# A change to a kernel

A Trainium2 kernel in raw Bass. Each change is traced through the code before it is run; then its result is given, and at the end why.

## The inputs

From the reference program:

~~~python
kernel_name = 'mk_xattn_ffn_d1_seqx_r2_3bedf5'
~~~

The reference program's inputs, by name, type and shape:

~~~text
x: float32 [4, 2048, 512]
ctx_1024: float32 [4, 154, 512]
L0_xattn_Wq: float32 [512, 1024]
L0_xattn_Wkv: float32 [512, 2048]
L0_xattn_Wout: float32 [1024, 512]
L0_xattn_bout: float32 [512]
L0_ffn_w1: float32 [2048, 512]
L0_ffn_b1: float32 [2048]
L0_ffn_w2: float32 [512, 2048]
L0_ffn_b2: float32 [512]
L0_ffn_gamma: float32 [512]
L0_ffn_beta: float32 [512]
~~~

## The kernel

This version passes the check below.

~~~python
import concourse.bass as bass
from concourse import mybir
from contextlib import ExitStack
FP32 = mybir.dt.float32
BF16 = mybir.dt.bfloat16
I16 = mybir.dt.int16
ALU = mybir.AluOpType
ACT = mybir.ActivationFunctionType
AX = mybir.AxisListType
P = 128
B, S, D = 4, 2048, 512
HID = 2048
KV = 154
INNER = 1024
T = B * S // P
KD, KH, KI = D // P, HID // P, INNER // P
HALF = HID // 2
BODY = 8
TURNS = T // BODY
TAIL = KV - P
NB = B * (TAIL + 1)
WELEMS = HID * D
EPS = 1e-5
QMAX = 127.0
OFFSET = 2 ** 14
ROUND = 1.5 * 2 ** 23
MAGIC = ROUND + OFFSET
def block_program(nc, x, ctxT, wvT, wout, bout, w1T, b1, w2T, b2, gamma, beta, out, tail_rows):
    es = ExitStack()
    with es:
        def sb(name, shape, dt=FP32):
            return es.enter_context(nc.sbuf_tensor(name, shape, dt))
        def ps(name, shape, dt=FP32):
            return es.enter_context(nc.psum_tensor(name, shape, dt))
        def sem(name):
            return es.enter_context(nc.semaphore(name))
        w1q = sb("w1q", [P, KD, HID], BF16)
        w2q = sb("w2q", [P, KH, D], BF16)
        gamma_b = sb("gamma_b", [P, D])
        beta_b = sb("beta_b", [P, D])
        b2_b = sb("b2_b", [P, D])
        bout_b = sb("bout_b", [P, D])
        b1_b = sb("b1_b", [P, HID])
        attn = sb("attn", [P, 4 * B, D])
        ident = sb("ident", [P, P], BF16)
        x1 = sb("x1", [P, 8, D])
        xb = sb("xb", [P, 8, D])
        hx = sb("hx", [P, 4, D])
        xqT = sb("xqT", [P, 2, KD, P], BF16)
        hid = sb("hid", [P, 2, HID])
        hround = sb("hround", [P, 2, HID])
        hqT = sb("hqT", [P, 2, KH, P], BF16)
        y = sb("y", [P, 4, D])
        stat6 = sb("stat6", [P, 8, 6])
        mv = sb("mv", [P, 8, 2])
        var_e = sb("var_e", [P, 8])
        rstd = sb("rstd", [P, 8])
        xmax = sb("xmax", [P, 8])
        xstep = sb("xstep", [P, 8])
        xscale = sb("xscale", [P, 8])
        xdeq = sb("xdeq", [P, 8])
        hmax = sb("hmax", [P, 8])
        hstep = sb("hstep", [P, 8])
        hscale = sb("hscale", [P, 8])
        hdeq = sb("hdeq", [P, 8])
        neg_half = sb("neg_half", [P, 1])
        flat = xb[:, 2:8, :].rearrange("p r n -> p (r n)")
        ctx = flat[:, 0:KD * B * KV].rearrange("p (k n) -> p k n", k=KD)
        ctx_tail = flat[:, KD * B * KV:KD * (B * KV + NB)]\
            .rearrange("p (k n) -> p k n", k=KD)
        raw = sb("raw", [P, 2 * KI, D])
        wv_raw, wout_raw = raw[:, 0:KI, :], raw[:, KI:2 * KI, :]
        w2_raw = raw[:, :, :].rearrange("p k n -> p (k n)")
        w1_raw = [hid, hround]
        wvo = hqT[:, :, :, :].rearrange("p a k n -> p (a k n)").bitcast(FP32)\
            .rearrange("p (k n) -> p k n", k=KD)
        tail_out = y[0:NB, 0, :]
        pick_mean = y[0:NB, 1, 0:P]
        wpart = sb("wpart", [P, 2, 16])
        wsum = sb("wsum", [P, 2])
        wmean = sb("wmean", [P, 2])
        wscale = sb("wscale", [P, 2])
        ones = sb("ones", [P, P])
        p_ffn1 = ps("p_ffn1", [P, HID])
        p_hT = ps("p_hT", [P, KH, P], BF16)
        p_xT = ps("p_xT", [P, KD, 2 * P], BF16)
        p_y = ps("p_y", [P, D])
        p_mean = p_xT[:, :, :].rearrange("p k n -> p (k n)").bitcast(FP32)
        p_wsum = p_hT[:, :, :].rearrange("p k n -> p (k n)").bitcast(FP32)
        ins_loaded = [sem(f"ins_loaded{i}") for i in range(KI)]
        ctx_loaded = sem("ctx_loaded")
        w1_loaded = [sem(f"w1_loaded{k}") for k in range(2)]
        w2_loaded = [sem(f"w2_loaded{k}") for k in range(4)]
        vec_loaded = sem("vec_loaded")
        b1_loaded = sem("b1_loaded")
        ones_set, ident_set = sem("ones_set"), sem("ident_set")
        wvo_done, wvo_copied = sem("wvo_done"), sem("wvo_copied")
        ctx_means, tail_gathered = sem("ctx_means"), sem("tail_gathered")
        attn_done, attn_copied = sem("attn_done"), sem("attn_copied")
        mean_done, mean_copied = sem("mean_done"), sem("mean_copied")
        pick_set = sem("pick_set")
        tail_stored = sem("tail_stored")
        attn_spread = [sem(f"attn_spread{b}") for b in range(B)]
        wparts_done = [sem(f"wparts_done{j}") for j in range(2)]
        wsum_done = [sem(f"wsum_done{j}") for j in range(2)]
        wtotal_done = [sem(f"wtotal_done{j}") for j in range(2)]
        wmean_done = [sem(f"wmean_done{j}") for j in range(2)]
        wscale_done = [sem(f"wscale_done{j}") for j in range(2)]
        wround_done = [sem(f"wround_done{j}") for j in range(2)]
        wclip_done = [sem(f"wclip_done{j}") for j in range(2)]
        wround_dve = [sem(f"wround_dve{j}") for j in range(2)]
        wclip_dve = [sem(f"wclip_dve{j}") for j in range(2)]
        wq_ready = [sem(f"wq_ready{j}") for j in range(2)]
        x_loaded = [sem(f"x_loaded{r}") for r in range(8)]
        x1_ready, xb_ready = sem("x1_ready"), sem("xb_ready")
        bn_done, stats_ready = sem("bn_done"), sem("stats_ready")
        var_e_done, rstd_ready = sem("var_e_done"), sem("rstd_ready")
        xstd_done, xgamma_done, xnormed = sem("xstd_done"), sem("xgamma_done"), sem("xnormed")
        xmax_done, xstep_done, xscale_ready = sem("xmax_done"), sem("xstep_done"), sem("xscale_ready")
        xdeq_ready, xround_done = sem("xdeq_ready"), sem("xround_done")
        xT_done, xqT_ready = sem("xT_done"), sem("xqT_ready")
        ffn1_done, bias_done, gelu_done = sem("ffn1_done"), sem("bias_done"), sem("gelu_done")
        hmax_done, hstep_done, hscale_ready = sem("hmax_done"), sem("hstep_done"), sem("hscale_ready")
        hdeq_ready, hround_done = sem("hdeq_ready"), sem("hround_done")
        hT_done, hqT_ready = sem("hT_done"), sem("hqT_ready")
        ffn2_done, y_ready = sem("ffn2_done"), sem("y_ready")
        y_stored = [sem(f"y_stored{r}") for r in range(4)]
        def col(t, c):
            return t[:, c % 8:c % 8 + 1]
        def live(i, c, ahead):
            return not isinstance(i, int) or 0 <= BODY * i + c + ahead < T
        def run(eng, step, before=None):
            for c in range(BODY):
                if before and c in before:
                    before[c]()
                step(0, c)
            with eng.Fori(1, TURNS - 1) as i:
                for c in range(BODY):
                    step(i, c)
            for c in range(BODY):
                step(TURNS - 1, c)
            for c in range(3):
                step(TURNS, c)
        def w_piece(j, n):
            return w1_raw[n // 2][:, n % 2, :] if j == 0 else w2_raw[:, n * HID:(n + 1) * HID]
        def wq_piece(j, n):
            return w1q[:, n, :] if j == 0 else w2q[:, 4 * n:4 * n + 4, :].rearrange("p k n -> p (k n)")
        block = es.enter_context(nc.Block())
        @block.sync
        def _(sp):
            def load_x(t):
                sp.dma_start(x1[:, t, :], x[t * P:(t + 1) * P, :]).then_inc(x_loaded[t], 16)
            for k in range(KI):
                sp.dma_start(wv_raw[:, k, :], wvT[k * P:(k + 1) * P, :]).then_inc(ins_loaded[k], 16)
            sp.dma_start(bout_b[:, :], bout.partition_broadcast(P)).then_inc(vec_loaded, 16)
            for k in range(2):
                for h in range(2):
                    sp.dma_start(w1_raw[k][:, h, :], w1T[(2 * k + h) * P:(2 * k + h + 1) * P, :])\
                        .then_inc(w1_loaded[k], 16)
            for v, t in ((gamma_b, gamma), (beta_b, beta), (b2_b, b2)):
                sp.dma_start(v[:, :], t.partition_broadcast(P)).then_inc(vec_loaded, 16)
            for t in range(6):
                load_x(t)
            def load_w2(k):
                sp.dma_start(raw[:, 4 * k:4 * k + 4, :],
                             w2T[k * 4 * P:(k + 1) * 4 * P, :].rearrange("(k p) n -> p k n", p=P))\
                    .then_inc(w2_loaded[k], 16)
            def spread_tail(b):
                mean = tail_rows[B * TAIL + b, :]
                sp.dma_start(attn[0:TAIL, 4 * b + 1, :], tail_rows[b * TAIL:(b + 1) * TAIL, :])\
                    .then_inc(attn_spread[b], 16)
                sp.dma_start(attn[TAIL:P, 4 * b + 1, :], mean.partition_broadcast(P - TAIL))\
                    .then_inc(attn_spread[b], 16)
                for r in ((2, 3) if b else (3,)):
                    sp.dma_start(attn[:, 4 * b + r, :], mean.partition_broadcast(P))\
                        .then_inc(attn_spread[b], 16)
            sp.wait_ge(wvo_done, 4)
            load_w2(0)
            load_w2(1)
            sp.wait_ge(attn_copied, 1)
            sp.dma_start(tail_rows, tail_out).then_inc(tail_stored, 16)
            load_w2(2)
            sp.wait_ge(tail_stored, 16)
            spread_tail(0)
            load_w2(3)
            load_x(6)
            load_x(7)
            sp.dma_start(b1_b[:, :], b1.partition_broadcast(P)).then_inc(b1_loaded, 16)
            for b in range(1, B):
                spread_tail(b)
            def step(i, c):
                s = BODY * i + c
                if live(i, c, 8):
                    sp.wait_ge(xb_ready, s + 1)
                    sp.dma_start(x1[:, c, :], x[bass.ds((s + 8) * P, P), :]).then_inc(x_loaded[c], 16)
                if live(i, c, -3):
                    sp.wait_ge(y_ready, s - 2)
                    sp.dma_start(out[bass.ds((s - 3) * P, P), :], y[:, (c - 3) % 4, :])\
                        .then_inc(y_stored[(c - 3) % 4], 16)
            run(sp, step)
            for r in range(4):
                sp.wait_ge(y_stored[r], 16 * (T // 4))
        @block.gpsimd
        def _(pool):
            pool.memset(ones[:, :], 1.0).then_inc(ones_set, 1)
            pool.memset(neg_half[:, :], -0.5).then_inc(ones_set, 1)
            pool.memset(ident[:, :], 0.0).then_inc(ident_set, 1)
            pool.wait_ge(ident_set, 1)
            pool.affine_select(out=ident[:, :], in_=ident[:, :], compare_op=ALU.not_equal, fill=1.0,
                               base=0, pattern=[[-1, P]], channel_multiplier=1).then_inc(ident_set, 1)
            pool.memset(pick_mean, 0.0).then_inc(pick_set, 1)
            pool.wait_ge(pick_set, 1)
            pool.affine_select(out=pick_mean, in_=pick_mean, compare_op=ALU.not_equal, fill=1.0,
                               base=-(B * TAIL), pattern=[[0, P]], channel_multiplier=1).then_inc(pick_set, 1)
            def add_attention(i, c):
                tok, r = (i, c + 2) if c + 2 < BODY else (i + 1, c + 2 - BODY)
                if isinstance(tok, int):
                    tok = tok % TURNS
                at = 2 * tok + r if r < 2 else 4 * (tok // 2) + 2
                if isinstance(tok, int):
                    a = attn[:, at, :]
                else:
                    a = attn[:, bass.ds(at, 1), :].rearrange("p a n -> p (a n)")
                pool.tensor_tensor(x1[:, c, :], x1[:, c, :], a, ALU.add).then_inc(x1_ready, 1)
            def factor(t, c):
                pool.tensor_scalar(col(var_e, c), mv[:, c % 8, 1:2], 1.0 + EPS, EPS * EPS,
                                   ALU.mult, ALU.add).then_inc(var_e_done, 1)
                pool.wait_ge(var_e_done, t + 1)
                pool.tensor_tensor(col(rstd, c), col(var_e, c), neg_half[:, :], ALU.pow)\
                    .then_inc(rstd_ready, 1)
            def affine(t, c):
                h = hx[:, c % 4, :]
                pool.wait_ge(xstd_done, t + 1)
                pool.tensor_tensor(h, h, gamma_b[:, :], ALU.mult).then_inc(xgamma_done, 1)
                pool.wait_ge(xgamma_done, t + 1)
                pool.tensor_tensor(h, h, beta_b[:, :], ALU.add).then_inc(xnormed, 1)
            def round_h(t, c):
                pool.wait_ge(xscale_ready, t + 1)
                pool.tensor_tensor(col(xdeq, c), col(xstep, c), wmean[:, 0:1], ALU.mult)\
                    .then_inc(xdeq_ready, 1)
                h = hx[:, c % 4, :]
                pool.tensor_scalar(h, h, col(xscale, c), MAGIC, ALU.mult, ALU.add)\
                    .then_inc(xround_done, 1)
            def add_b2(t, c, slot_used):
                pool.wait_ge(xstd_done, t + 1)
                if slot_used:
                    pool.wait_ge(y_ready, t - 7)
                pool.tensor_tensor(xb[:, c % 8, :], x1[:, c % 8, :], b2_b[:, :], ALU.add)\
                    .then_inc(xb_ready, 1)
            def first_sum(t):
                pool.wait_ge(x_loaded[t], 16)
                add_attention(0, t)
            def first_factor(t):
                pool.wait_ge(stats_ready, t + 1)
                factor(t, t)
            pool.wait_ge(ones_set, 2)
            pool.wait_ge(mean_copied, 1)
            first_sum(0)
            first_sum(1)
            first_factor(0)
            pool.wait_ge(vec_loaded, 64)
            affine(0, 0)
            first_factor(1)
            pool.wait_ge(wmean_done[0], 1)
            round_h(0, 0)
            affine(1, 1)
            first_sum(2)
            round_h(1, 1)
            first_sum(3)
            first_factor(2)
            affine(2, 2)
            first_sum(4)
            first_factor(3)
            add_b2(0, 0, False)
            first_sum(5)
            add_b2(1, 1, False)
            def step(i, c):
                s = BODY * i + c
                if live(i, c, 1) and live(i, c, -1):
                    round_h(s + 1, c + 1)
                n, r = i + (c + 6) // BODY, (c + 6) % BODY
                if live(i, c, -2):
                    pool.wait_ge(hstep_done, s - 1)
                    if not live(i, c, -3):
                        pool.wait_ge(wmean_done[1], 1)
                if live(i, c, 6):
                    pool.wait_ge(x_loaded[r], 16 * (n + 1))
                if live(i, c, 4):
                    pool.wait_ge(stats_ready, s + 5)
                if live(i, c, -2):
                    pool.tensor_tensor(col(hdeq, c - 2), col(hstep, c - 2), wmean[:, 1:2], ALU.mult)\
                        .then_inc(hdeq_ready, 1)
                if live(i, c, 6):
                    add_attention(n, r)
                if live(i, c, 4):
                    factor(s + 4, c + 4)
                if live(i, c, 2):
                    add_b2(s + 2, c + 2, live(i, c, -6))
                if live(i, c, 3):
                    affine(s + 3, c + 3)
            def rest_of_attention():
                pool.wait_ge(attn_copied, 1 + B)
                for b in range(B):
                    pool.wait_ge(attn_spread[b], 64 if b else 48)
            before = {0: lambda: pool.wait_ge(attn_copied, 1 + B),
                      1: rest_of_attention}
            run(pool, step, before)
        @block.scalar
        def _(act):
            for k in range(KI):
                act.dma_start(wout_raw[:, k, :], wout[k * P:(k + 1) * P, :]).then_inc(ins_loaded[k], 16)
            act.dma_start(ctx[:, :, :], ctxT.rearrange("(k p) n -> p k n", p=P)).then_inc(ctx_loaded, 16)
            for m in range(KD):
                act.wait_ge(wvo_done, m + 1)
                nc.scalar.activation(wvo[:, m, :], p_ffn1[:, m * D:(m + 1) * D], ACT.Copy)\
                    .then_inc(wvo_copied, 1)
            def round_weights(j):
                act.wait_ge(wscale_done[j], 1)
                for n in range(2):
                    w = w_piece(j, n)
                    nc.scalar.activation(w, w, ACT.Copy, scale=wscale[:, j:j + 1], bias=ROUND)\
                        .then_inc(wround_done[j], 1)
            def put_out(j, n):
                act.wait_ge(wclip_done[j], n + 1)
                nc.scalar.activation(wq_piece(j, n), w_piece(j, n), ACT.Copy, bias=-ROUND)\
                    .then_inc(wq_ready[j], 1)
            def evac_x(t, c):
                act.wait_ge(xT_done, t + 1)
                nc.scalar.activation(xqT[:, c % 2, :, :], p_xT[:, :, 0:P].bitcast(I16),
                                     ACT.Copy, bias=-float(OFFSET)).then_inc(xqT_ready, 1)
            round_weights(0)
            put_out(0, 0)
            act.wait_ge(mean_done, 1)
            nc.scalar.activation(attn[:, 2, :], p_mean, ACT.Copy).then_inc(mean_copied, 1)
            put_out(0, 1)
            for n in range(8):
                if n % 2 == 0:
                    act.wait_ge(w2_loaded[n // 2], 16)
                if n >= 1:
                    act.wait_ge(wparts_done[1], n)
                nc.scalar.activation(y[:, 2:4, :], raw[:, 2 * n:2 * n + 2, :], ACT.Abs,
                                     accum_out=wpart[:, 1, n:n + 1]).then_inc(wparts_done[1], 1)
                if n == 6:
                    evac_x(0, 0)
            round_weights(1)
            def step(i, c):
                s = BODY * i + c
                if live(i, c, -2):
                    for h in range(2):
                        act.wait_ge(hT_done, 2 * (s - 2) + h + 1)
                        if h == 0 and live(i, c, -4):
                            act.wait_ge(ffn2_done, s - 3)
                        nc.scalar.activation(hqT[:, c % 2, 8 * h:8 * h + 8, :],
                                             p_hT[:, 8 * h:8 * h + 8, :].bitcast(I16),
                                             ACT.Copy, bias=-float(OFFSET)).then_inc(hqT_ready, 1)
                if live(i, c, -1):
                    act.wait_ge(hscale_ready, s)
                    if live(i, c, -3):
                        act.wait_ge(hT_done, 2 * (s - 2))
                    nc.scalar.activation(hround[:, (c - 1) % 2, :], hid[:, (c - 1) % 2, :], ACT.Copy,
                                         scale=col(hscale, c - 1), bias=MAGIC).then_inc(hround_done, 1)
                if live(i, c, 0):
                    act.wait_ge(bias_done, 2 * s + 1)
                    g = hid[:, c % 2, 0:HALF]
                    nc.scalar.activation(g, g, ACT.Gelu).then_inc(gelu_done, 1)
                if live(i, c, 1):
                    if live(i, c, -1):
                        act.wait_ge(ffn1_done, 2 * s)
                    evac_x(s + 1, c + 1)
                if live(i, c, 0):
                    act.wait_ge(bias_done, 2 * s + 2)
                    g = hid[:, c % 2, HALF:HID]
                    nc.scalar.activation(g, g, ACT.Gelu).then_inc(gelu_done, 1)
            def finish_w2():
                for n in range(2):
                    put_out(1, n)
            run(act, step, {1: finish_w2})
        @block.vector
        def _(dve):
            dve.wait_ge(ctx_loaded, 16)
            for b in range(B):
                nc.vector.tensor_reduce(ctx_tail[:, :, B * TAIL + b], ctx[:, :, b * KV:(b + 1) * KV], AX.X, ALU.add)\
                    .then_inc(ctx_means, 1)
                nc.vector.tensor_copy(ctx_tail[:, :, b * TAIL:(b + 1) * TAIL],
                                      ctx[:, :, b * KV + P:(b + 1) * KV]).then_inc(tail_gathered, 1)
            dve.wait_ge(ctx_means, B)
            nc.vector.tensor_scalar(ctx_tail[:, :, B * TAIL:NB], ctx_tail[:, :, B * TAIL:NB],
                                    1.0 / KV, None, ALU.mult).then_inc(tail_gathered, 1)
            def mean(j, parts):
                dve.wait_ge(wparts_done[j], parts)
                nc.vector.tensor_reduce(wsum[:, j:j + 1], wpart[:, j, 0:parts], AX.X, ALU.add)\
                    .then_inc(wsum_done[j], 1)
                dve.wait_ge(wtotal_done[j], 1)
                nc.vector.tensor_scalar(wmean[:, j:j + 1], p_wsum[:, j * D:j * D + 1], 1.0 / WELEMS, EPS,
                                        ALU.mult, ALU.max).then_inc(wmean_done[j], 1)
                dve.wait_ge(wmean_done[j], 1)
                nc.vector.reciprocal(wscale[:, j:j + 1], wmean[:, j:j + 1]).then_inc(wscale_done[j], 1)
            def round_weights(j):
                dve.wait_ge(wscale_done[j], 1)
                for n in (2, 3):
                    w = w_piece(j, n)
                    nc.vector.tensor_scalar(w, w, wscale[:, j:j + 1], ROUND, ALU.mult, ALU.add)\
                        .then_inc(wround_dve[j], 1)
            def clip(j, n):
                if n < 2:
                    dve.wait_ge(wround_done[j], n + 1)
                else:
                    dve.wait_ge(wround_dve[j], n - 1)
                w = w_piece(j, n)
                nc.vector.tensor_scalar(w, w, ROUND - 1.0, ROUND + 1.0, ALU.max, ALU.min)\
                    .then_inc(wclip_done[j] if n < 2 else wclip_dve[j], 1)
            def put_out(j, n):
                dve.wait_ge(wclip_dve[j], n - 1)
                nc.vector.tensor_scalar(wq_piece(j, n), w_piece(j, n), -ROUND, None, ALU.add)\
                    .then_inc(wq_ready[j], 1)
            for k in range(2):
                dve.wait_ge(w1_loaded[k], 32)
                nc.vector.tensor_reduce(wpart[:, 0, 8 * k:8 * k + 8],
                                        w1_raw[k][:, :, :].rearrange("p h (a n) -> p (h a) n", n=D),
                                        AX.X, ALU.add, apply_absolute_value=True).then_inc(wparts_done[0], 8)
            mean(0, 16)
            round_weights(0)
            clip(0, 0)
            dve.wait_ge(vec_loaded, 16)
            dve.wait_ge(attn_done, 1)
            nc.vector.tensor_tensor(tail_out, p_y[0:NB, :], bout_b[0:NB, :], ALU.add).then_inc(attn_copied, 1)
            def attn_rows(b):
                dve.wait_ge(attn_done, b + 2)
                nc.vector.tensor_tensor(attn[:, 4 * b, :], p_ffn1[:, b * D:(b + 1) * D], bout_b[:, :], ALU.add)\
                    .then_inc(attn_copied, 1)
            def standardise(t, c):
                nc.vector.tensor_scalar(hx[:, c % 4, :], x1[:, c % 8, :],
                                        mv[:, c % 8, 0:1], col(rstd, c),
                                        ALU.subtract, ALU.mult).then_inc(xstd_done, 1)
            def h_max(t, c):
                dve.wait_ge(xnormed, t + 1)
                nc.vector.tensor_reduce(col(xmax, c), hx[:, c % 4, :], AX.X, ALU.max,
                                        apply_absolute_value=True).then_inc(xmax_done, 1)
            def h_step(t, c):
                dve.wait_ge(xmax_done, t + 1)
                nc.vector.tensor_scalar(col(xstep, c), col(xmax, c), EPS, 1.0 / QMAX,
                                        ALU.max, ALU.mult).then_inc(xstep_done, 1)
            def statistics(t, c):
                dve.wait_ge(x1_ready, t + 1)
                nc.vector.bn_stats(stat6[:, c % 8, :], x1[:, c % 8, :]).then_inc(bn_done, 1)
            def first_stats(t):
                statistics(t, t)
                dve.wait_ge(bn_done, t + 1)
                nc.vector.bn_aggr(mv[:, t, :], stat6[:, t, :]).then_inc(stats_ready, 1)
            def first_standardise(t):
                dve.wait_ge(rstd_ready, t + 1)
                standardise(t, t)
            def first_scale(t):
                h_max(t, t)
                h_step(t, t)
                dve.wait_ge(xstep_done, t + 1)
                nc.vector.reciprocal(col(xscale, t), col(xstep, t)).then_inc(xscale_ready, 1)
            clip(0, 1)
            clip(0, 2)
            attn_rows(0)
            first_stats(0)
            clip(0, 3)
            first_stats(1)
            first_standardise(0)
            put_out(0, 2)
            attn_rows(1)
            first_standardise(1)
            first_scale(0)
            put_out(0, 3)
            attn_rows(2)
            first_stats(2)
            first_scale(1)
            first_standardise(2)
            attn_rows(3)
            mean(1, 8)
            first_stats(3)
            first_stats(4)
            round_weights(1)
            dve.wait_ge(b1_loaded, 16)
            def finish_w2():
                for n in range(4):
                    clip(1, n)
                for n in (2, 3):
                    put_out(1, n)
            def bias(i, c, s, h):
                dve.wait_ge(ffn1_done, 2 * s + h + 1)
                nc.vector.scalar_tensor_tensor(hid[:, c % 2, h * HALF:(h + 1) * HALF],
                                               p_ffn1[:, h * HALF:(h + 1) * HALF], col(xdeq, c),
                                               b1_b[:, h * HALF:(h + 1) * HALF], ALU.mult, ALU.add)\
                    .then_inc(bias_done, 1)
            def step(i, c):
                s = BODY * i + c
                if live(i, c, 3):
                    dve.wait_ge(rstd_ready, s + 4)
                    if live(i, c, -1):
                        dve.wait_ge(xT_done, s)
                    standardise(s + 3, c + 3)
                if live(i, c, -3):
                    dve.wait_ge(ffn2_done, s - 2)
                    dve.wait_ge(hdeq_ready, s - 2)
                    dve.wait_ge(xb_ready, s - 2)
                    if live(i, c, -7):
                        dve.wait_ge(y_stored[(c - 3) % 4], 16 * (2 * i + (c - 3) // 4))
                    nc.vector.scalar_tensor_tensor(y[:, (c - 3) % 4, :], p_y[:, :], col(hdeq, c - 3),
                                                   xb[:, (c - 3) % 8, :], ALU.mult, ALU.add)\
                        .then_inc(y_ready, 1)
                if live(i, c, -1):
                    dve.wait_ge(gelu_done, 2 * s)
                    nc.vector.tensor_reduce(col(hmax, c - 1), hid[:, (c - 1) % 2, :], AX.X, ALU.max,
                                            apply_absolute_value=True).then_inc(hmax_done, 1)
                if live(i, c, -1):
                    dve.wait_ge(hmax_done, s)
                    nc.vector.tensor_scalar(col(hstep, c - 1), col(hmax, c - 1), EPS, 1.0 / QMAX,
                                            ALU.max, ALU.mult).then_inc(hstep_done, 1)
                    dve.wait_ge(hstep_done, s)
                    nc.vector.reciprocal(col(hscale, c - 1), col(hstep, c - 1)).then_inc(hscale_ready, 1)
                if live(i, c, 0):
                    dve.wait_ge(xdeq_ready, s + 1)
                    if live(i, c, -2):
                        dve.wait_ge(hround_done, s - 1)
                    bias(i, c, s, 0)
                if live(i, c, 2):
                    h_max(s + 2, c + 2)
                if live(i, c, 5):
                    statistics(s + 5, c + 5)
                if live(i, c, 2):
                    h_step(s + 2, c + 2)
                if live(i, c, 0):
                    bias(i, c, s, 1)
                if live(i, c, 2):
                    dve.wait_ge(xstep_done, s + 3)
                    if live(i, c, 5):
                        dve.wait_ge(bn_done, s + 6)
                    nc.vector.reciprocal(col(xscale, c + 2), col(xstep, c + 2)).then_inc(xscale_ready, 1)
                if live(i, c, 5):
                    nc.vector.bn_aggr(mv[:, (c + 5) % 8, :], stat6[:, (c + 5) % 8, :]).then_inc(stats_ready, 1)
            run(dve, step, {1: finish_w2})
        @block.tensor
        def _(pe):
            for k in range(KI):
                pe.wait_ge(ins_loaded[k], 32)
                for m in range(KD):
                    mm = nc.tensor.matmul(p_ffn1[:, m * D:(m + 1) * D], wv_raw[:, k, m * P:(m + 1) * P],
                                          wout_raw[:, k, :], start=(k == 0), stop=(k == KI - 1))
                    if k == KI - 1:
                        mm.then_inc(wvo_done, 1)
            pe.wait_ge(ones_set, 1)
            pe.wait_ge(wsum_done[0], 1)
            nc.tensor.matmul(p_wsum[:, 0:1], ones[:, :], wsum[:, 0:1], start=True, stop=True)\
                .then_inc(wtotal_done[0], 1)
            pe.wait_ge(tail_gathered, B + 1)
            for k in range(KD):
                pe.wait_ge(wvo_copied, k + 1)
                mm = nc.tensor.matmul(p_y[0:NB, :], ctx_tail[:, k, :], wvo[:, k, :],
                                      start=(k == 0), stop=(k == KD - 1))
            mm.then_inc(attn_done, 1)
            for b in range(B):
                for k in range(KD):
                    mm = nc.tensor.matmul(p_ffn1[:, b * D:(b + 1) * D], ctx[:, k, b * KV:b * KV + P],
                                          wvo[:, k, :], start=(k == 0), stop=(k == KD - 1))
                    if b == 0 and k == 1:
                        pe.wait_ge(pick_set, 2)
                        pe.wait_ge(attn_copied, 1)
                        nc.tensor.matmul(p_mean, pick_mean, tail_out, start=True, stop=True)\
                            .then_inc(mean_done, 1)
                mm.then_inc(attn_done, 1)
            pe.wait_ge(ident_set, 2)
            def transpose_h(t, c):
                pe.wait_ge(xround_done, t + 1)
                low = hx[:, c % 4, :].bitcast(BF16).rearrange("p (n two) -> p n two", two=2)[:, :, 0]
                for k in range(KD):
                    tr = nc.tensor.transpose(p_xT[:, k, 0:P], low[:, k * P:(k + 1) * P], ident[:, :])
                tr.then_inc(xT_done, 1)
            transpose_h(0, 0)
            pe.wait_ge(wsum_done[1], 1)
            nc.tensor.matmul(p_wsum[:, D:D + 1], ones[:, :], wsum[:, 1:2], start=True, stop=True)\
                .then_inc(wtotal_done[1], 1)
            def step(i, c):
                s = BODY * i + c
                if live(i, c, -2):
                    pe.wait_ge(hround_done, s - 1)
                    if not live(i, c, -3):
                        pe.wait_ge(wmean_done[1], 1)
                    else:
                        pe.wait_ge(hqT_ready, 2 * (s - 2))
                    low = hround[:, c % 2, :].bitcast(BF16).rearrange("p (n two) -> p n two", two=2)[:, :, 0]
                    for k in range(KH):
                        tr = nc.tensor.transpose(p_hT[:, k, :], low[:, k * P:(k + 1) * P], ident[:, :])
                        if k % 8 == 7:
                            tr.then_inc(hT_done, 1)
                if live(i, c, 0):
                    if not live(i, c, -1):
                        pe.wait_ge(wq_ready[0], KD)
                    pe.wait_ge(xqT_ready, s + 1)
                    for n in range(4):
                        if not live(i, c, -1):
                            pe.wait_ge(attn_copied, 2 + n)
                        if n % 2 == 0 and live(i, c, -1):
                            pe.wait_ge(bias_done, 2 * (s - 1) + n // 2 + 1)
                        for k in range(KD):
                            mm = nc.tensor.matmul(p_ffn1[:, n * D:(n + 1) * D], xqT[:, c % 2, k, :],
                                                  w1q[:, k, n * D:(n + 1) * D], start=(k == 0), stop=(k == KD - 1))
                        if n % 2 == 1:
                            mm.then_inc(ffn1_done, 1)
                if live(i, c, 1):
                    pe.wait_ge(xqT_ready, s + 1)
                    transpose_h(s + 1, c + 1)
                if live(i, c, -2):
                    if not live(i, c, -3):
                        pe.wait_ge(wq_ready[1], 4)
                    else:
                        pe.wait_ge(y_ready, s - 2)
                    for k in range(KH):
                        if k % 8 == 0:
                            pe.wait_ge(hqT_ready, 2 * (s - 2) + k // 8 + 1)
                        mm = nc.tensor.matmul(p_y[:, :], hqT[:, c % 2, k, :], w2q[:, k, :],
                                              start=(k == 0), stop=(k == KH - 1))
                    mm.then_inc(ffn2_done, 1)
            run(pe, step)
def kernel(x, ctx_1024, L0_xattn_Wq, L0_xattn_Wkv, L0_xattn_Wout, L0_xattn_bout,
           L0_ffn_w1, L0_ffn_b1, L0_ffn_w2, L0_ffn_b2, L0_ffn_gamma, L0_ffn_beta):
    import numpy as np
    import concourse.bacc as bacc
    from concourse.bass_utils import run_bass_kernel_spmd
    f = np.ascontiguousarray
    ctx = np.asarray(ctx_1024)
    arrays = {
        "x": f(np.roll(np.asarray(x).reshape(B * S, D), -2 * P, axis=0)),
        "ctxT": f(ctx.reshape(B * KV, D).T),
        "wvT": f(np.asarray(L0_xattn_Wkv)[:, INNER:].T),
        "wout": f(np.asarray(L0_xattn_Wout)),
        "bout": f(np.asarray(L0_xattn_bout)),
        "w1T": f(np.asarray(L0_ffn_w1).T),
        "b1": f(np.asarray(L0_ffn_b1)),
        "w2T": f(np.asarray(L0_ffn_w2).T),
        "b2": f(np.asarray(L0_ffn_b2)),
        "gamma": f(np.asarray(L0_ffn_gamma)),
        "beta": f(np.asarray(L0_ffn_beta)),
    }
    nc = bacc.Bacc("TRN2", target_bir_lowering=False, num_devices=1)
    args = {n: nc.dram_tensor(n, a.shape, mybir.dt.from_np(a.dtype), kind="ExternalInput").ap()
            for n, a in arrays.items()}
    out = nc.dram_tensor("out", (B * S, D), FP32, kind="ExternalOutput").ap()
    tail_rows = nc.dram_tensor("tail_rows", (NB, D), FP32, kind="Internal").ap()
    block_program(nc, out=out, tail_rows=tail_rows, **args)
    r = run_bass_kernel_spmd(nc, [arrays], core_ids=[0])
    return np.roll(np.asarray(r.results[0]["out"]), 2 * P, axis=0).reshape(B, S, D)
~~~

## The check

Each version is built for the chip and then run in the instruction-level simulator with its race detector on. The run must end, and the outputs must be finite and agree with the reference within bounds. A version can fail by a data race, a semaphore race, a deadlock, NaN or inf, wrong values, a read of memory that it has not written, or a refusal by the build. The simulator fills memory that was never written with NaN and refuses most reads of bytes that still belong to an earlier tile. The race detector takes semaphore waits and drains, with what follows from them, as order. Queue order serves between TensorE's matmuls and transposes, except in the row-tile case below; on another engine it does not order a compute instruction's write after an earlier compute instruction's read, whatever the distance. It also counts as data races, when nothing orders them, two engines on one PSUM bank and 32-partition quadrant, reads included; two matmuls from different row tiles of one tiling mode into one bank and quadrant; and two Pool instructions in which different Q7 cores both read or both write the same 16 partitions, the cores being counted from each operand's start partition. A wait on an engine's compute instruction covers its earlier compute instructions. Most reads of SBUF or PSUM bytes last written under another tensor's name are refused, padding included.

## Change 1, to the kernel above

~~~diff
--- before.py
+++ after.py
@@ -106,10 +106,8 @@
         wtotal_done = [sem(f"wtotal_done{j}") for j in range(2)]
         wmean_done = [sem(f"wmean_done{j}") for j in range(2)]
         wscale_done = [sem(f"wscale_done{j}") for j in range(2)]
-        wround_done = [sem(f"wround_done{j}") for j in range(2)]
-        wclip_done = [sem(f"wclip_done{j}") for j in range(2)]
+        wround_act = [sem(f"wround_act{j}") for j in range(2)]
         wround_dve = [sem(f"wround_dve{j}") for j in range(2)]
-        wclip_dve = [sem(f"wclip_dve{j}") for j in range(2)]
         wq_ready = [sem(f"wq_ready{j}") for j in range(2)]
         x_loaded = [sem(f"x_loaded{r}") for r in range(8)]
         x1_ready, xb_ready = sem("x1_ready"), sem("xb_ready")
@@ -129,10 +127,8 @@
             return t[:, c % 8:c % 8 + 1]
         def live(i, c, ahead):
             return not isinstance(i, int) or 0 <= BODY * i + c + ahead < T
-        def run(eng, step, before=None):
-            for c in range(BODY):
-                if before and c in before:
-                    before[c]()
+        def run(eng, step, first=0):
+            for c in range(first, BODY):
                 step(0, c)
             with eng.Fori(1, TURNS - 1) as i:
                 for c in range(BODY):
@@ -175,17 +171,15 @@
                     sp.dma_start(attn[:, 4 * b + r, :], mean.partition_broadcast(P))\
                         .then_inc(attn_spread[b], 16)
             sp.wait_ge(wvo_done, 4)
-            load_w2(0)
-            load_w2(1)
+            for k in range(4):
+                load_w2(k)
+            sp.dma_start(b1_b[:, :], b1.partition_broadcast(P)).then_inc(b1_loaded, 16)
             sp.wait_ge(attn_copied, 1)
             sp.dma_start(tail_rows, tail_out).then_inc(tail_stored, 16)
-            load_w2(2)
             sp.wait_ge(tail_stored, 16)
             spread_tail(0)
-            load_w2(3)
             load_x(6)
             load_x(7)
-            sp.dma_start(b1_b[:, :], b1.partition_broadcast(P)).then_inc(b1_loaded, 16)
             for b in range(1, B):
                 spread_tail(b)
             def step(i, c):
@@ -241,6 +235,9 @@
                 h = hx[:, c % 4, :]
                 pool.tensor_scalar(h, h, col(xscale, c), MAGIC, ALU.mult, ALU.add)\
                     .then_inc(xround_done, 1)
+            def hidden_deq(t, c):
+                pool.tensor_tensor(col(hdeq, c), col(hstep, c), wmean[:, 1:2], ALU.mult)\
+                    .then_inc(hdeq_ready, 1)
             def add_b2(t, c, slot_used):
                 pool.wait_ge(xstd_done, t + 1)
                 if slot_used:
@@ -263,48 +260,50 @@
             first_factor(1)
             pool.wait_ge(wmean_done[0], 1)
             round_h(0, 0)
-            affine(1, 1)
             first_sum(2)
             round_h(1, 1)
             first_sum(3)
             first_factor(2)
-            affine(2, 2)
             first_sum(4)
+            round_h(2, 2)
             first_factor(3)
+            first_sum(5)
+            first_factor(4)
+            round_h(3, 3)
+            pool.wait_ge(wmean_done[1], 1)
+            pool.wait_ge(hstep_done, 1)
+            hidden_deq(0, 0)
+            affine(4, 4)
+            first_sum(6)
+            first_factor(5)
             add_b2(0, 0, False)
-            first_sum(5)
             add_b2(1, 1, False)
+            pool.wait_ge(attn_copied, 1 + B)
+            for b in range(B):
+                pool.wait_ge(attn_spread[b], 64 if b else 48)
+            first_sum(7)
             def step(i, c):
                 s = BODY * i + c
-                if live(i, c, 1) and live(i, c, -1):
+                if live(i, c, 1) and live(i, c, -3):
                     round_h(s + 1, c + 1)
                 n, r = i + (c + 6) // BODY, (c + 6) % BODY
-                if live(i, c, -2):
+                if live(i, c, -2) and live(i, c, -3):
                     pool.wait_ge(hstep_done, s - 1)
-                    if not live(i, c, -3):
-                        pool.wait_ge(wmean_done[1], 1)
                 if live(i, c, 6):
                     pool.wait_ge(x_loaded[r], 16 * (n + 1))
                 if live(i, c, 4):
                     pool.wait_ge(stats_ready, s + 5)
-                if live(i, c, -2):
-                    pool.tensor_tensor(col(hdeq, c - 2), col(hstep, c - 2), wmean[:, 1:2], ALU.mult)\
-                        .then_inc(hdeq_ready, 1)
+                if live(i, c, -2) and live(i, c, -3):
+                    hidden_deq(s - 2, c - 2)
                 if live(i, c, 6):
                     add_attention(n, r)
                 if live(i, c, 4):
                     factor(s + 4, c + 4)
-                if live(i, c, 2):
-                    add_b2(s + 2, c + 2, live(i, c, -6))
+                if live(i, c, 0):
+                    add_b2(s, c, live(i, c, -8))
                 if live(i, c, 3):
                     affine(s + 3, c + 3)
-            def rest_of_attention():
-                pool.wait_ge(attn_copied, 1 + B)
-                for b in range(B):
-                    pool.wait_ge(attn_spread[b], 64 if b else 48)
-            before = {0: lambda: pool.wait_ge(attn_copied, 1 + B),
-                      1: rest_of_attention}
-            run(pool, step, before)
+            run(pool, step, 2)
         @block.scalar
         def _(act):
             for k in range(KI):
@@ -314,25 +313,18 @@
                 act.wait_ge(wvo_done, m + 1)
                 nc.scalar.activation(wvo[:, m, :], p_ffn1[:, m * D:(m + 1) * D], ACT.Copy)\
                     .then_inc(wvo_copied, 1)
-            def round_weights(j):
+            def round_weights(j, n):
                 act.wait_ge(wscale_done[j], 1)
-                for n in range(2):
-                    w = w_piece(j, n)
-                    nc.scalar.activation(w, w, ACT.Copy, scale=wscale[:, j:j + 1], bias=ROUND)\
-                        .then_inc(wround_done[j], 1)
-            def put_out(j, n):
-                act.wait_ge(wclip_done[j], n + 1)
-                nc.scalar.activation(wq_piece(j, n), w_piece(j, n), ACT.Copy, bias=-ROUND)\
-                    .then_inc(wq_ready[j], 1)
+                nc.scalar.activation(wq_piece(j, n).bitcast(I16), w_piece(j, n), ACT.Copy,
+                                     scale=wscale[:, j:j + 1]).then_inc(wround_act[j], 1)
             def evac_x(t, c):
                 act.wait_ge(xT_done, t + 1)
                 nc.scalar.activation(xqT[:, c % 2, :, :], p_xT[:, :, 0:P].bitcast(I16),
                                      ACT.Copy, bias=-float(OFFSET)).then_inc(xqT_ready, 1)
-            round_weights(0)
-            put_out(0, 0)
+            round_weights(0, 0)
+            round_weights(0, 1)
             act.wait_ge(mean_done, 1)
             nc.scalar.activation(attn[:, 2, :], p_mean, ACT.Copy).then_inc(mean_copied, 1)
-            put_out(0, 1)
             for n in range(8):
                 if n % 2 == 0:
                     act.wait_ge(w2_loaded[n // 2], 16)
@@ -342,7 +334,8 @@
                                      accum_out=wpart[:, 1, n:n + 1]).then_inc(wparts_done[1], 1)
                 if n == 6:
                     evac_x(0, 0)
-            round_weights(1)
+            round_weights(1, 0)
+            round_weights(1, 1)
             def step(i, c):
                 s = BODY * i + c
                 if live(i, c, -2):
@@ -371,10 +364,7 @@
                     act.wait_ge(bias_done, 2 * s + 2)
                     g = hid[:, c % 2, HALF:HID]
                     nc.scalar.activation(g, g, ACT.Gelu).then_inc(gelu_done, 1)
-            def finish_w2():
-                for n in range(2):
-                    put_out(1, n)
-            run(act, step, {1: finish_w2})
+            run(act, step)
         @block.vector
         def _(dve):
             dve.wait_ge(ctx_loaded, 16)
@@ -395,23 +385,16 @@
                                         ALU.mult, ALU.max).then_inc(wmean_done[j], 1)
                 dve.wait_ge(wmean_done[j], 1)
                 nc.vector.reciprocal(wscale[:, j:j + 1], wmean[:, j:j + 1]).then_inc(wscale_done[j], 1)
-            def round_weights(j):
+            def round_weights(j, n):
                 dve.wait_ge(wscale_done[j], 1)
-                for n in (2, 3):
-                    w = w_piece(j, n)
-                    nc.vector.tensor_scalar(w, w, wscale[:, j:j + 1], ROUND, ALU.mult, ALU.add)\
-                        .then_inc(wround_dve[j], 1)
+                nc.vector.tensor_scalar(wq_piece(j, n).bitcast(I16), w_piece(j, n), wscale[:, j:j + 1], None,
+                                        ALU.mult).then_inc(wround_dve[j], 1)
             def clip(j, n):
                 if n < 2:
-                    dve.wait_ge(wround_done[j], n + 1)
+                    dve.wait_ge(wround_act[j], n + 1)
                 else:
                     dve.wait_ge(wround_dve[j], n - 1)
-                w = w_piece(j, n)
-                nc.vector.tensor_scalar(w, w, ROUND - 1.0, ROUND + 1.0, ALU.max, ALU.min)\
-                    .then_inc(wclip_done[j] if n < 2 else wclip_dve[j], 1)
-            def put_out(j, n):
-                dve.wait_ge(wclip_dve[j], n - 1)
-                nc.vector.tensor_scalar(wq_piece(j, n), w_piece(j, n), -ROUND, None, ALU.add)\
+                nc.vector.tensor_scalar(wq_piece(j, n), wq_piece(j, n).bitcast(I16), -1.0, 1.0, ALU.max, ALU.min)\
                     .then_inc(wq_ready[j], 1)
             for k in range(2):
                 dve.wait_ge(w1_loaded[k], 32)
@@ -419,8 +402,9 @@
                                         w1_raw[k][:, :, :].rearrange("p h (a n) -> p (h a) n", n=D),
                                         AX.X, ALU.add, apply_absolute_value=True).then_inc(wparts_done[0], 8)
             mean(0, 16)
-            round_weights(0)
-            clip(0, 0)
+            round_weights(0, 2)
+            round_weights(0, 3)
+            clip(0, 2)
             dve.wait_ge(vec_loaded, 16)
             dve.wait_ge(attn_done, 1)
             nc.vector.tensor_tensor(tail_out, p_y[0:NB, :], bout_b[0:NB, :], ALU.add).then_inc(attn_copied, 1)
@@ -455,39 +439,67 @@
                 h_step(t, t)
                 dve.wait_ge(xstep_done, t + 1)
                 nc.vector.reciprocal(col(xscale, t), col(xstep, t)).then_inc(xscale_ready, 1)
-            clip(0, 1)
-            clip(0, 2)
-            attn_rows(0)
-            first_stats(0)
-            clip(0, 3)
-            first_stats(1)
-            first_standardise(0)
-            put_out(0, 2)
-            attn_rows(1)
-            first_standardise(1)
-            first_scale(0)
-            put_out(0, 3)
-            attn_rows(2)
-            first_stats(2)
-            first_scale(1)
-            first_standardise(2)
-            attn_rows(3)
-            mean(1, 8)
-            first_stats(3)
-            first_stats(4)
-            round_weights(1)
-            dve.wait_ge(b1_loaded, 16)
-            def finish_w2():
-                for n in range(4):
-                    clip(1, n)
-                for n in (2, 3):
-                    put_out(1, n)
-            def bias(i, c, s, h):
+            def first_affine(t):
+                h = hx[:, t, :]
+                dve.wait_ge(xstd_done, t + 1)
+                nc.vector.tensor_tensor(h, h, gamma_b[:, :], ALU.mult).then_inc(xgamma_done, 1)
+                dve.wait_ge(xgamma_done, t + 1)
+                nc.vector.tensor_tensor(h, h, beta_b[:, :], ALU.add).then_inc(xnormed, 1)
+            def bias(c, s, h):
                 dve.wait_ge(ffn1_done, 2 * s + h + 1)
                 nc.vector.scalar_tensor_tensor(hid[:, c % 2, h * HALF:(h + 1) * HALF],
                                                p_ffn1[:, h * HALF:(h + 1) * HALF], col(xdeq, c),
                                                b1_b[:, h * HALF:(h + 1) * HALF], ALU.mult, ALU.add)\
                     .then_inc(bias_done, 1)
+            def gelu_max(t, c):
+                dve.wait_ge(gelu_done, 2 * (t + 1))
+                nc.vector.tensor_reduce(col(hmax, c), hid[:, c % 2, :], AX.X, ALU.max,
+                                        apply_absolute_value=True).then_inc(hmax_done, 1)
+                dve.wait_ge(hmax_done, t + 1)
+                nc.vector.tensor_scalar(col(hstep, c), col(hmax, c), EPS, 1.0 / QMAX,
+                                        ALU.max, ALU.mult).then_inc(hstep_done, 1)
+                dve.wait_ge(hstep_done, t + 1)
+                nc.vector.reciprocal(col(hscale, c), col(hstep, c)).then_inc(hscale_ready, 1)
+            clip(0, 3)
+            clip(0, 0)
+            clip(0, 1)
+            attn_rows(0)
+            first_stats(0)
+            first_stats(1)
+            first_standardise(0)
+            attn_rows(1)
+            first_scale(0)
+            first_standardise(1)
+            first_affine(1)
+            first_scale(1)
+            attn_rows(2)
+            first_stats(2)
+            mean(1, 8)
+            attn_rows(3)
+            first_standardise(2)
+            first_affine(2)
+            dve.wait_ge(b1_loaded, 16)
+            dve.wait_ge(xdeq_ready, 1)
+            bias(0, 0, 0)
+            round_weights(1, 2)
+            bias(0, 0, 1)
+            first_scale(2)
+            round_weights(1, 3)
+            first_stats(3)
+            gelu_max(0, 0)
+            for n in (0, 1, 2, 3):
+                clip(1, n)
+            dve.wait_ge(xdeq_ready, 2)
+            bias(1, 1, 0)
+            bias(1, 1, 1)
+            first_standardise(3)
+            first_affine(3)
+            first_scale(3)
+            for t in (4, 5):
+                first_stats(t)
+            dve.wait_ge(xT_done, 1)
+            first_standardise(4)
+            first_stats(6)
             def step(i, c):
                 s = BODY * i + c
                 if live(i, c, 3):
@@ -505,20 +517,12 @@
                                                    xb[:, (c - 3) % 8, :], ALU.mult, ALU.add)\
                         .then_inc(y_ready, 1)
                 if live(i, c, -1):
-                    dve.wait_ge(gelu_done, 2 * s)
-                    nc.vector.tensor_reduce(col(hmax, c - 1), hid[:, (c - 1) % 2, :], AX.X, ALU.max,
-                                            apply_absolute_value=True).then_inc(hmax_done, 1)
-                if live(i, c, -1):
-                    dve.wait_ge(hmax_done, s)
-                    nc.vector.tensor_scalar(col(hstep, c - 1), col(hmax, c - 1), EPS, 1.0 / QMAX,
-                                            ALU.max, ALU.mult).then_inc(hstep_done, 1)
-                    dve.wait_ge(hstep_done, s)
-                    nc.vector.reciprocal(col(hscale, c - 1), col(hstep, c - 1)).then_inc(hscale_ready, 1)
+                    gelu_max(s - 1, c - 1)
                 if live(i, c, 0):
                     dve.wait_ge(xdeq_ready, s + 1)
                     if live(i, c, -2):
                         dve.wait_ge(hround_done, s - 1)
-                    bias(i, c, s, 0)
+                    bias(c, s, 0)
                 if live(i, c, 2):
                     h_max(s + 2, c + 2)
                 if live(i, c, 5):
@@ -526,7 +530,7 @@
                 if live(i, c, 2):
                     h_step(s + 2, c + 2)
                 if live(i, c, 0):
-                    bias(i, c, s, 1)
+                    bias(c, s, 1)
                 if live(i, c, 2):
                     dve.wait_ge(xstep_done, s + 3)
                     if live(i, c, 5):
@@ -534,7 +538,7 @@
                     nc.vector.reciprocal(col(xscale, c + 2), col(xstep, c + 2)).then_inc(xscale_ready, 1)
                 if live(i, c, 5):
                     nc.vector.bn_aggr(mv[:, (c + 5) % 8, :], stat6[:, (c + 5) % 8, :]).then_inc(stats_ready, 1)
-            run(dve, step, {1: finish_w2})
+            run(dve, step, 2)
         @block.tensor
         def _(pe):
             for k in range(KI):
~~~

### Trace

1. Inventory, in diff order.
   - Semaphores: `wround_done`, `wclip_done` and `wclip_dve` go; `wround_act` arrives.
   - `run` takes `first` in place of `before`.
   - SP: all four `load_w2` and the `b1_b` load now stand ahead of the `attn_copied` wait.
   - Pool: a longer prologue (sums 0–7, factors 0–5, `round_h` 0–3, `hidden_deq(0)`, affines 0 and 4); `add_b2` is two steps later; the loop starts at step 2.
   - ACT: `round_weights(j, n)` writes `wq_piece(j, n).bitcast(I16)`; `put_out` goes.
   - DVE: the same int16 write for n = 2, 3; `clip` does all four pieces into bf16; `first_affine`, early `bias` and `gelu_max`; the loop starts at step 2.

2. SP. Does loading all of w2 early overwrite `wv_raw` or `wout_raw`? `sp.wait_ge(wvo_done, 4)` covers the last k = 7 matmuls, hence every PE read of `raw`. `b1_b` is its own buffer. `tail_stored`, `spread_tail` and tiles 6 and 7 keep their order. Closed.

3. Weight path. w1 pieces 0, 1 are in `hid` and 2, 3 in `hround`. ACT writes int16 into `w1q` pieces 0, 1 after `wscale_done[0]`; DVE writes 2, 3.
   - `clip(0, 0)` waits `wround_act` 1, `clip(0, 1)` waits 2, `clip(0, 2)` and `clip(0, 3)` wait `wround_dve` 1 and 2.
   - The clip reads int16 and writes bf16 on the same bytes, two bytes each at equal offsets, under the same tensor name.
   - Four clips raise `wq_ready[0]` to KD = 4; for w2 they reach the 4 that PE waits for. `w2q` piece n is four blocks of 512, or 2048 elements, which matches `raw`.
   - SBUF operands only, all legal on both engines.

4. Values. The old pair added ROUND and subtracted it; the new code relies on the fp32-to-int16 output conversion. Would truncation be a fault? It would change many ternary weights. The Trainium skill does not say how this conversion rounds, and no printed line settles it. Scaled weights are weight over mean magnitude, so range is not a concern for ordinary weights. This stays as residual risk.

5. Reuse of `hid`. `bias(0, 0, 0)` overwrites w1 pieces 0 and 1. ACT's reads are closed by the two clip waits, DVE's own reduce by `wparts_done[0]` at 16 in `mean`. `hround(0)` on ACT waits `hscale_ready` 1, a later DVE instruction than the waited rounding of pieces 2 and 3. `bias(1, 1, ...)` uses the other half of `hid`, still without any hidden reader. `bias(2)` in step 2 keeps its wait on `hround_done` 1. No race.

6. `first_affine` on DVE. DVE itself waits only `vec_loaded` 16, so is `gamma_b` covered? Before `first_affine(1)`, `first_scale(0)` waits `xnormed` 1, which Pool raises after `vec_loaded` 64. Covered transitively.

   Two engines now raise `xgamma_done` and `xnormed`. Pool makes 1 of each; DVE starts after `xnormed` 1 and makes 2, 3, 4, with a wait on each. Pool's `affine(4)` waits `xstd_done` 5, issued after `first_scale(3)` waited `xnormed` 4. No increment can satisfy another's wait.

7. Prologue cycle hunt.
   - DVE `bias(0, 0, 0)` needs `ffn1_done` 1; PE needs `wq_ready[0]` 4, `xqT_ready` 1 and `attn_copied` up to 3 (5 for `ffn1_done` 2). `attn_rows(3)` precedes the bias, and `evac_x(0, 0)` follows ACT's n = 6 pass.
   - `mean(1, 8)` needs PE's second `p_wsum` matmul, behind `transpose_h(0, 0)`, fed by `round_h(0, 0)` from `first_scale(0)`. All earlier on DVE.
   - `first_standardise(2)` needs `rstd_ready` 3 from `first_factor(2)`, fed by `first_stats(2)` earlier. Pool's `round_h(2, 2)` needs `first_scale(2)`, after `bias(0, 0, 1)`; that needs nothing later from Pool.
   - `gelu_max(0, 0)` needs `gelu_done` 2; ACT step 0 needs `xT_done` 2, through `round_h(1, 1)`. Available.
   - `bias(1, ...)` needs PE step 1: `bias_done` 1 and 2, `xqT_ready` 2. Available.
   - `first_standardise(3)` needs `first_factor(3)` from `first_stats(3)`, already issued. `first_stats(4)` and `(5)` need sums 4 and 5, which Pool issues before it waits for `stats_ready` 5.
   - `first_standardise(4)` needs `first_factor(4)`, then Pool's `affine(4, 4)` follows; `first_stats(6)` needs `first_sum(6)` after that. No cycle.

8. Counts at step 2. Stats 0–6, standardise 0–4, scales 0–3 and biases 0–1 are done. Step 2 does standardise 5, `gelu_max(1)`, bias 2, maximum 4, statistics 7: contiguous, with `xnormed` 5 and `x1_ready` 8 from the prologue. Pool step 2 does sum 8 (`x_loaded[0]` 32), factor 6, `add_b2(2)`, affine 5. Guard `live(i, c, -3)` starts `round_h(4)` and `hidden_deq(1)` at s = 3. Contiguous. Middle trip s = 20: Pool sum 26 needs SP step 18, hence `xb_ready` 19 from Pool step 18. DVE's y(17) needs `xb_ready` 18. Last: `add_b2(63)` at s = 63, `hidden_deq(63)` at s = 65; 64 tiles each.

9. Shared slots.
   - `hx` slot 0: standardise 4 waits `xT_done` 1; h_max(0) is closed by `xmax_done`.
   - `xb` slots 2–7 hold ctx; `add_b2(2)` follows `attn_copied` 5, past all attention matmuls. `add_b2(0)` and `(1)` use slots outside it. On reuse `add_b2(8)` waits `y_ready` 1.
   - `y` slot 0 is `tail_out`, read by the store DMA. The y(0) write follows `first_stats(6)`, hence `x_loaded[6]`, hence SP's wait on `tail_stored`.
   - `attn[:, 3]` is first read by `first_sum(7)` (tok 1, r 1), after the spread waits; sums 0–6 read `attn[:, 2]`, covered by `mean_copied`.
   - PSUM: the skill has two engines on one bank and quadrant collide. Step 1 matmuls to banks 0, 1 follow `bias_done` 1, to 2, 3 `bias_done` 2. `p_hT` still waits `wmean_done[1]`.

10. Weighing: no race, cycle or unwritten read appears. The riskiest new ordering is DVE reading `gamma_b` without its own full wait, closed by `xnormed` 1 behind Pool's `vec_loaded` 64. What remains is the rounding of the int16 conversion, which would show as wrong values. The forecast is a pass.

Verdict before the run: it passes the check (chance of passing: 85 in 100).

### Result

The version passed the check.

## Why change 1 passed

A near version deadlocked:

~~~text
DeadlockException: Deadlock detected!
simulate(): machine quiescent with 6 timeline(s) still parked — deadlock:
  The program has branches, so an instruction said to be still to come may never run.
  Core 0: PL is stuck at I-845 (TensorTensor, kernel.py:239): hstep_done (Sem177) is 64 and must be >= 65. Everything found on this core that adds to it has run; DVE I-2213 (TensorScalarPtr, kernel.py:459) is the last in program order.
  Core 0: ACT is stuck at I-3883 (EventSemaphore, just after kernel.py:346): barrier_Pool_Activation_PE_DVE_SP_release (Sem97) is 0 and must be >= 1. PL I-3892 (EventSemaphore) would add 4, but comes 4 instructions after I-845, where PL is stuck.
[cut]
~~~

From that version to this one:

~~~diff
--- before.py
+++ after.py
@@ -288,5 +288,5 @@
                     round_h(s + 1, c + 1)
                 n, r = i + (c + 6) // BODY, (c + 6) % BODY
-                if live(i, c, -3):
+                if live(i, c, -2) and live(i, c, -3):
                     pool.wait_ge(hstep_done, s - 1)
                 if live(i, c, 6):
@@ -294,5 +294,5 @@
                 if live(i, c, 4):
                     pool.wait_ge(stats_ready, s + 5)
-                if live(i, c, -3):
+                if live(i, c, -2) and live(i, c, -3):
                     hidden_deq(s - 2, c - 2)
                 if live(i, c, 6):
@@ -498,4 +498,5 @@
             for t in (4, 5):
                 first_stats(t)
+            dve.wait_ge(xT_done, 1)
             first_standardise(4)
             first_stats(6)
~~~

The easiest place to break was the guard on Pool's `hidden_deq`. The prologue issues `hidden_deq(0, 0)`, so the step at s = 2 must skip it. `live(i, c, -3)` does this, since 2 - 3 is negative.

That term alone is wrong at the other end. T is 64 and TURNS is 8, and `run` ends with steps 64, 65 and 66. At s = 66, `live(i, c, -3)` tests 63 and is true, so `pool.wait_ge(hstep_done, s - 1)` would ask for 65. `gelu_max` raises `hstep_done` once per tile, 64 in all.

The near version used that single term in both guards. Its message shows this: PL stuck at I-845, `hstep_done` 64, must be >= 65, with every adder run. The message puts the wait at the `hidden_deq` TensorTensor. ACT's stall is secondary: the barrier release it needs comes after I-845.

In this version `if live(i, c, -2) and live(i, c, -3):` tests 64 as well at s = 66 and skips both wait and multiply. Tile 63 is served at s = 65, where the wait is for 64.

The rule comes from code and message: a wait must not exceed the total its increments can reach.

The trace in hindsight. One sentence of step 5 is false: it says that `bias(0, 0, 0)` overwrites w1 pieces 0 and 1, but it writes only `hid[:, 0, 0:HALF]`, the first half of piece 0; `bias(0, 0, 1)` writes the rest of piece 0, and `bias(1, 1, ...)` writes piece 1. The two clip waits and the wait for `wparts_done[0]` at 16 that step 5 names precede all of these writes, so its finding of no race stands. Step 8 decided it: `hidden_deq(63) at s = 65` and 64 tiles each recount correctly, as do its start at s = 3 and the middle trip. It did not run the closing step s = 66, where the `live(i, c, -2)` half of the guard matters, and it named only `live(i, c, -3)`, so the riskiest line was closed incompletely. Step 4 left the fp32-to-int16 rounding open; the pass settles the values in the simulator, while the chip's conversion is not run. The prologue cycle hunt of step 7 and the slot orders of step 9 agree with the pass.

To carry over. When the first iterations of a software pipeline move into a prologue, evaluate each new guard at the skipped first step and at every closing step, and compare each wait's value there with the semaphore's final total.
